# A change to a kernel

A Trainium2 kernel in raw Bass. Each change is traced through the code before it is run; then its result is given, and at the end why.

## The inputs

The reference program's inputs, by name, type and shape:

~~~text
L0_attn_x: float32 [8, 256, 128]
L0_attn_Wz: float32 [128, 128]
L0_attn_bz: float32 [128]
L0_attn_Wh: float32 [128, 128]
L0_attn_bh: float32 [128]
L0_ffn_Wqkv: float32 [6, 128, 3072]
L0_ffn_q_scale: float32 [6, 64]
L0_ffn_k_scale: float32 [6, 64]
L0_ffn_Wo: float32 [6, 1024, 128]
L0_ffn_ln_g: float32 [6, 128]
L0_ffn_ln_b: float32 [6, 128]
L0_ffn_W1: float32 [6, 128, 682]
L0_ffn_b1: float32 [6, 682]
L0_ffn_W2: float32 [6, 341, 128]
L0_ffn_b2: float32 [6, 128]
L1_attn_Wqa: float32 [128, 64]
L1_attn_Wqb: float32 [64, 128]
L1_attn_Wkva: float32 [128, 32]
L1_attn_Wkvb: float32 [32, 64]
L1_attn_Wout: float32 [128, 128]
L1_attn_bout: float32 [128]
L1_ffn_W1: float32 [8, 128, 512]
L1_ffn_b1: float32 [8, 512]
L1_ffn_W2: float32 [8, 512, 128]
L1_ffn_b2: float32 [8, 128]
L1_ffn_Wg: float32 [128, 8]
L1_ffn_bg: float32 [8]
~~~

## The kernel

This version passes the check below. Parts that the changes do not touch are left out, as marked.

~~~python
import math
from contextlib import ExitStack
import numpy as np
import concourse.bass as bass
from concourse import mybir
from concourse.bass import ds
F32 = mybir.dt.float32
BF16 = mybir.dt.bfloat16
I32 = mybir.dt.int32
U32 = mybir.dt.uint32
ALU = mybir.AluOpType
ACT = mybir.ActivationFunctionType
AX = mybir.AxisListType
P = 128
D = 128
NB, SEQ = 8, 256
NT = SEQ // P
DEPTH = 6
HEADS, DH = 16, 64
INNER = HEADS * DH
WIN = 32
NWT = P // WIN
NW = SEQ // WIN
HH = HEADS // 2
QK_SCALE = 8.0
HP = HH // 2
UPB = NT * 2
# ... lines 28 to 39 left out
NEG = -1e30
MAGIC = float(0x5F3759DF)
NR_STEPS = 11
CONST_COLS = {}
_at = 0
for _name, _n in (("ident", P), ("rot", NT * 4 * DH), ("rope", 2 * SEQ), ("rowmask", GRP), ("zsel", P), ("iota", NE),
                  ("band", 512), ("bandsel", NT * P), ("causal", NT * 512)):
    CONST_COLS[_name] = (_at, _at + _n)
    _at += _n
CONST_N = _at
class Signal:
    def __init__(self, sem, per=1, credit=0):
        self.sem, self.per, self.credit = sem, per, credit
    def after(self, n, k=None):
        return (n + self.credit) * self.per + (self.per if k is None else k) if self.per > 1 else n + self.credit + 1
    def start(self, eng):
        if self.credit:
            eng.sem_inc(self.sem, self.credit * self.per)
def steps(eng, count, lag):
    for s in range(lag):
        yield s, (lambda d, s=s: s >= d)
    with eng.Fori(lag, count) as s:
        yield s, (lambda d: True)
    for s in range(count, count + lag):
        yield s, (lambda d, s=s: s - d < count)
def mixed_kernel(nc, A, out):
    with ExitStack() as ctx:
        def sb(name, shape, dt=F32):
            return ctx.enter_context(nc.sbuf_tensor(name, shape, dt))
        def sig(name, per=1, credit=0):
            return Signal(ctx.enter_context(nc.semaphore(name)), per, credit)
        bank = [ctx.enter_context(nc.psum_tensor(f"bank{i}", [P, 512], F32)) for i in range(8)]
        const = sb("const", [P, CONST_N])
        def cst(name):
            a, b = CONST_COLS[name]
            return const[:, a:b]
# ... lines 76 to 83 stand in the diff
        uT = sb("uT", [P, NB * SEQ])
        lnin = sb("lnin", [P, SEQ])
        lns = sb("lns", [P, SEQ])
        lnk = sb("lnk", [P, NT, P])
        lnx = sb("lnx", [P, NT, P])
        lnst = sb("lnst", [P, NT, 6])
        lnmv = sb("lnmv", [P, NT, 2])
        lnve = sb("lnve", [P, NT])
        lny = sb("lny", [P, NT])
        xnF = sb("xnF", [P, SEQ])
        xnT = xnF[:, 0:SEQ]
        wzh = sb("wzh", [P, 2, D])
        bzh = sb("bzh", [P, 2])
        wqkv = sb("wqkv", [P, 3 * INNER])
        wo = sb("wo", [P, HEADS // 2, D])
        qks = sb("qks", [P, 4, DH])
        rot = sb("rot_t", [P, NT, 4, DH])
        xs = sb("xs", [P, SEQ])
        sq = sb("sq", [P, HEADS, DH])
        sqh = sb("sqh", [P, HEADS, DH // 2])
        ss = sb("ss", [P, UPB, HEADS])
        rn = sb("rn", [P, UPB, HEADS])
        nt_ = sb("nt", [P, 2 * HEADS])
        mhalf = sb("mhalf", [P, HEADS])
        t1 = sb("t1", [P, 2, HH, DH])
# ... lines 109 to 115 stand in the diff
        mx = sb("mx", [P, 2, HH])
        pr = sb("pr", [P, 2, HH, 2 * WIN])
        psm = sb("psm", [P, 2, HH])
        rinv = sb("rinv", [P, 2, HH])
        pT = sb("pT", [P, HP, P])
        ob = sb("ob", [P, 2, HH, DH])
        attT = sb("attT", [P, HEADS // 2, SEQ])
        w1 = sb("w1", [P, 2 * FF])
        w2 = sb("w2", [P, FC, D])
        lngb = sb("lngb", [P, 2])
        b1c = sb("b1c", [P, 2, FC])
        b2c = sb("b2c", [P, 1])
        gs = sb("gs", [P, FC, SEQ])
        hT = sb("hT", [P, FC, SEQ])
        wqa, wqb, wkva = sb("wqa", [P, QL]), sb("wqb", [QL, 2, P]), sb("wkva", [P, KVL])
        wkvn, wkb, wvb = sb("wkvn", [KVL, KVH, QD, 2]), sb("wkb", [KVL, 2, P]), sb("wvb", [KVL, KVH * QD])
        woutp, boutc = sb("woutp", [P, GRP, D]), sb("boutc", [P, 1])
        cqa, ckva = sb("cqa", [QL, SEQ]), sb("ckva", [KVL, SEQ])
        cq, ck = sb("cq", [P, SEQ]), sb("ck", [P, SEQ])
        cvn = sb("cvn", [P, NT, KVH, QD])
        cvp = sb("cvp", [P, NT, KVH, 32])
        zsel = cst("zsel")
        ZK = GRP * P // 32
        crs = sb("crs", [P, NT, 2, ZK])
        cmx, cnb = sb("cmx", [P, GRP]), sb("cnb", [P, 3, GRP])
        late = kBD[:, :, :, :, :].rearrange("p h q e k -> p (h q e k)")
        ckm = late[:, 0:1024].rearrange("p (j k) -> p j k", j=GRP)
        ct = late[:, 2048:3072].rearrange("p (m k) -> p m k", m=2)
        cp = late[:, 3072:4608].rearrange("p (g k) -> p g k", g=3)
        cpT = [vS[:, i].rearrange("p e q d -> p (e q d)") for i in range(UPB)] + [t1[:, i].rearrange("p h d -> p (h d)") for i in range(2)]
        NTB = len(cpT)
        cos_ = t2[:, :, :, :].rearrange("p m h d -> p m (h d)")
        late = attT[:, :, :].rearrange("p c k -> p (c k)")
# ... lines 149 to 174 left out
        cast_done = sig("cast_done")
# ... lines 176 to 196 left out
        qt_mm, kt_mm, s_mm = (sig(x, credit=4) for x in ("qt_mm", "kt_mm", "s_mm"))
        pt_mm, o_mm, ot_mm = (sig(x, credit=4) for x in ("pt_mm", "o_mm", "ot_mm"))
        y_mm = sig("y_mm", credit=6)
        q_sq, k_sq, v_ev = (sig(x, credit=2) for x in ("q_sq", "k_sq", "v_ev"))
        qt_ev, kt_ev, p_exp, pt_ev, ot_ev = (sig(x, credit=4) for x in ("qt_ev", "kt_ev", "p_exp", "pt_ev", "ot_ev"))
        q_mul, k_mul = sig("q_mul", credit=2), sig("k_mul", credit=2)
        s_max, p_sum, p_inv, o_norm = (sig(x, credit=4) for x in ("s_max", "p_sum", "p_inv", "o_norm"))
        ss_red, nr = sig("ss_red", credit=4), sig("nr", per=NR_STEPS)
        u_res = sig("u_res", credit=6)
        sq_half, q_add, k_add, q_norm, k_norm = (sig(x, credit=2) for x in ("sq_half", "q_add", "k_add", "q_norm", "k_norm"))
        v_dma = [sig(f"v_dma{j}", per=16 * (10 if j % NT == 0 else 8), credit=1) for j in range(UPB)]
        h_mm, f_mm = sig("h_mm", per=FC), sig("f_mm")
        g_act, h_mul = sig("g_act", per=FC), sig("h_mul", per=FC, credit=2)
        f_res = sig("f_res", credit=NB)
# ... lines 211 to 225 left out
        credited = {
            "pe": (ln_t1, ln_t2, q_mm, k_mm, v_mm, qt_mm, kt_mm, s_mm, pt_mm, o_mm, ot_mm, y_mm,
                   lat_mm, c_pq, c_pk, c_pv, c_s, c_pt, c_o, c_z, c_y, e_down),
            "act": (ln_out, ln_tok, q_sq, k_sq, v_ev, qt_ev, kt_ev, p_exp, pt_ev, ot_ev,
                    cv_ev, lat_ev, c_oev, c_exp, c_ptev, e_gelu),
            "dve": (ln_in, ln_st, ln_mv, ln_stats, q_mul, k_mul, s_max, p_sum, p_inv, o_norm,
                    ss_red, u_res, h_mul, f_res,
                    c_mq, c_mk, c_max, c_nb, c_rz, c_nrm, c_res, e_acc),
            "pool": (tabs, ln_ve, ln_rs, sq_half, q_add, k_add, q_norm, k_norm, c_cq, c_ck, c_cv),
# ... lines 235 to 259 left out
        def wide_rsqrt(pool, w):
            pool.wait_ge(w_mv.sem, w_mv.after(w))
            pool.tensor_scalar(wve[:, :], wmv[:, :, 1], EPS, 1.0, ALU.add, ALU.mult).then_inc(w_ve.sem, 1)
# ... lines 263 to 269 left out
        def wide_out(act, w, g, bank_, dst):
            act.wait_ge(w_back.sem, w_back.after(NGR * w + g))
            act.activation(dst[:, g * GW:(g + 1) * GW], bank_[:, :], ACT.Copy).then_inc(w_out.sem, 1)
# ... lines 273 to 278 left out
        def ln_keep(act, i, src):
            act.wait_ge(ln_t1.sem, ln_t1.after(i))
            act.wait_ge(ln_stats.sem, ln_stats.after(i - 1))
            act.activation(lnk[:, :, :].rearrange("p t d -> p (t d)"), src, ACT.Copy).then_inc(ln_tok.sem, 1)
# ... lines 283 to 299 left out
        def ln_rsqrt(pool, i):
# ... lines 301 to 303 left out
            pool.tensor_scalar(lnve[:, :], lnmv[:, :, 1], EPS, 1.0, ALU.add, ALU.mult).then_inc(ln_ve.sem, 1)
# ... lines 305 to 330 left out
        F_Q, F_T, F_S, F_P, F_O = 0, 2, 3, 4, 5
        def units(eng):
            for i, live in flow(eng):
                for j in range(UPB + 1):
                    def has(lag, j=j, live=live):
                        return (j - lag) % (UPB + 1) < UPB and live((lag - j + UPB) // (UPB + 1))
                    def unit(lag, i=i, j=j):
                        slot, it = (j - lag) % (UPB + 1), i - (lag - j + UPB) // (UPB + 1)
                        return it, slot, UPB * it + slot
                    yield i, j, live, has, unit
        def layers_pe(pe):
            for i, j, live, has, unit in units(pe):
                if j == UPB and live(2):
# ... lines 344 to 346 left out
                    for c in range(FC):
                        if c == 0:
                            pe.wait_ge(q_sq.sem, q_sq.after(UPB * i + UPB - 1) if live(0) else q_sq.after(UPB * NI - 1))
                            pe.wait_ge(h_mul.sem, h_mul.after(m - 1))
                        if c == 1:
                            pe.wait_ge(k_mul.sem, k_mul.after(UPB * i + UPB - 1) if live(0) else k_mul.after(UPB * NI - 1))
                        if c == 2:
                            pe.wait_ge(u_res.sem, u_res.after(UPB * (i - 1) + UPB - 1) if live(1) else u_res.after(UPB * NI - 1))
# ... lines 355 to 358 left out
                if has(F_Q):
                    _, _, n = unit(F_Q)
                    h, t = j // NT, j % NT
                    xt = xs[:, t * P:(t + 1) * P]
                    if j == 0:
                        pe.wait_ge(xs_in.sem, xs_in.after(i))
                        if live(3):
                            pe.wait_ge(h_mul.sem, h_mul.after(i - 3))
                    if t == 0:
                        pe.wait_ge(ld_qkv[h].sem, ld_qkv[h].after(i >> 3))
                    pe.wait_ge(q_sq.sem, q_sq.after(n - 1))
                    pe.matmul(bank[0][:, :], xt, wqkv[:, h * 512:(h + 1) * 512], start=True, stop=True).then_inc(q_mm.sem, 1)
                    pe.wait_ge(k_mul.sem, k_mul.after(n - 1))
                    pe.matmul(bank[1][:, :], xt, wqkv[:, INNER + h * 512:INNER + (h + 1) * 512],
                              start=True, stop=True).then_inc(k_mm.sem, 1)
                if j == 1 and live(2):
                    pe.wait_ge(qt_ev.sem, qt_ev.after(UPB * (i - 1) + 3) if live(1) else qt_ev.after(UPB * NI - 1))
                    ln_turn_in(pe, i - 2, lns, bank[3][:, 0:SEQ])
                if j == 2 and live(3):
                    m = i - 3
                    pe.wait_ge(ld_down.sem, ld_down.after(m >> 3))
                    pe.wait_ge(h_mul.sem, h_mul.after(m))
                    pe.wait_ge(p_exp.sem, p_exp.after(UPB * (i - 1) + 3) if live(1) else p_exp.after(UPB * NI - 1))
                    for c in range(FC):
                        mm = pe.matmul(bank[5][:, 0:SEQ], w2[0:FSZ[c], c, :], hT[0:FSZ[c], c, :], start=(c == 0), stop=(c == FC - 1))
                    mm.then_inc(f_mm.sem, 1)
                if j == 3 and live(2):
                    pe.wait_ge(pt_ev.sem, pt_ev.after(UPB * (i - 1) + 3) if live(1) else pt_ev.after(UPB * NI - 1))
                    ln_turn_out(pe, i - 2, bank[6][:, 0:SEQ])
                if has(F_Q):
                    pe.wait_ge(v_ev.sem, v_ev.after(n - 1))
                    if j > 0 and live(1):
                        _, _, o = unit(F_O)
# ... lines 392 to 412 stand in the diff
                    if has(F_T):
                        _, _, nt = unit(F_T)
                        pe.wait_ge(kt_ev.sem, kt_ev.after(nt - 1))
                    else:
                        pe.wait_ge(kt_ev.sem, kt_ev.after(UPB * (i - 1) + 3) if live(1) else kt_ev.after(UPB * NI - 1))
                    for p in range(HP):
                        mm = pe.transpose(bank[4][:, p * P:(p + 1) * P],
                                          ob[:, slot % 2, 2 * p:2 * p + 2, :].rearrange("q h k -> q (h k)"), ident)
                    mm.then_inc(ot_mm.sem, 1)
                if has(F_P):
                    _, slot, n = unit(F_P)
                    pe.wait_ge(p_exp.sem, p_exp.after(n))
                    pe.wait_ge(pt_ev.sem, pt_ev.after(n - 1))
                    if j == 4 and live(2):
                        pe.wait_ge(ln_out.sem, ln_out.after(i - 2))
                    for p in range(HP):
                        mm = pe.transpose(bank[6][:, p * P:(p + 1) * P],
                                          pr[:, slot % 2, 2 * p:2 * p + 2, :].rearrange("q h k -> q (h k)"), ident)
                    mm.then_inc(pt_mm.sem, 1)
                if has(F_T):
                    _, slot, n = unit(F_T)
                    pe.wait_ge(q_norm.sem, q_norm.after(n))
                    pe.wait_ge(qt_ev.sem, qt_ev.after(n - 1))
                    if j == 2 and live(2):
                        pe.wait_ge(ln_tok.sem, ln_tok.after(i - 2))
                    for p in range(HP):
                        mm = pe.transpose(bank[3][:, p * P:(p + 1) * P], qr[:, slot, p * P:(p + 1) * P], ident)
                    mm.then_inc(qt_mm.sem, 1)
                    pe.wait_ge(k_norm.sem, k_norm.after(n))
                    if has(F_O):
                        _, _, no = unit(F_O)
                        pe.wait_ge(ot_ev.sem, ot_ev.after(no))
                    elif live(1):
                        pe.wait_ge(ot_ev.sem, ot_ev.after(UPB * (i - 1) + 3))
                    for p in range(HP):
# ... lines 448 to 453 stand in the diff
                    pe.wait_ge(pt_ev.sem, pt_ev.after(n))
                    pe.wait_ge(v_dma[slot].sem, v_dma[slot].after(it))
                    pe.wait_ge(o_norm.sem, o_norm.after(n - 1))
                    for p in range(HP):
                        for w in range(NWT):
                            mm = pe.matmul(bank[7][w * WIN:(w + 1) * WIN, p * P:(p + 1) * P],
                                           pT[:, p, w * WIN:(w + 1) * WIN], vBD[:, h, t * NWT + w, :, p, :],
                                           start=True, stop=True)
                    mm.then_inc(o_mm.sem, 1)
                if has(F_O):
                    it, slot, n = unit(F_O)
                    h, t = slot // NT, slot % NT
                    if t == 0:
                        pe.wait_ge(ld_wo[h].sem, ld_wo[h].after(it >> 3))
                    pe.wait_ge(ot_ev.sem, ot_ev.after(n))
                    if has(F_Q):
                        _, _, nq = unit(F_Q)
                        pe.wait_ge(v_ev.sem, v_ev.after(nq))
                    else:
                        pe.wait_ge(u_res.sem, u_res.after(n - 1))
                        if j == 0 and live(3):
                            pe.wait_ge(h_mul.sem, h_mul.after(i - 3))
                    for c in range(HP):
                        mm = pe.matmul(bank[2][:, 0:P], wo[:, h * HP + c, :], attT[:, h * HP + c, t * P:(t + 1) * P],
# ... lines 478 to 483 stand in the diff
                    act.preload_act_table(ACT.Gelu)
                    for c in range(FC):
                        act.wait_ge(h_mm.sem, h_mm.after(m, c + 1))
                        act.activation(gs[0:FSZ[c], c, :], bank[c][0:FSZ[c], SEQ:2 * SEQ], ACT.Gelu,
                                       bias=b1c[0:FSZ[c], 1, c:c + 1]).then_inc(g_act.sem, 1)
                    act.preload_act_table(ACT.Exp)
                if has(F_Q):
                    _, _, n = unit(F_Q)
# ... lines 492 to 499 stand in the diff
                    m = i - 2
                    act.wait_ge(ld_up.sem, ld_up.after(m >> 3))
                    act.wait_ge(ln_t2.sem, ln_t2.after(m))
                    act.activation(xnF[:, :], bank[6][:, 0:SEQ], ACT.Identity, bias=lngb[:, 1:2],
                                   scale=lngb[:, 0:1]).then_inc(ln_out.sem, 1)
                if has(F_Q):
                    act.wait_ge(v_mm.sem, v_mm.after(n))
                    act.wait_ge(v_dma[j].sem, v_dma[j].after(i - 1))
                    act.activation(vS[:, j, :, :, :].rearrange("p e q d -> p q e d"),
                                   bank[2][:, :].rearrange("p (q e d) -> p q e d", e=2, d=DH), ACT.Copy).then_inc(v_ev.sem, 1)
                if has(F_O):
                    _, slot, n = unit(F_O)
                    h, t = slot // NT, slot % NT
                    act.wait_ge(ot_mm.sem, ot_mm.after(n))
                    act.activation(attT[:, h * HP:(h + 1) * HP, t * P:(t + 1) * P],
                                   bank[4][:, :].rearrange("p (a b) -> p a b", a=HP), ACT.Copy).then_inc(ot_ev.sem, 1)
                if has(F_P):
# ... lines 517 to 522 stand in the diff
                    for hd in range(HH):
# ... lines 524 to 539 stand in the diff
            y = rn[:, 2 * pair:2 * pair + 2, :].rearrange("p u h -> p (u h)")
            k = 0
            def link(ins):
                nonlocal k
                k += 1
                ins.then_inc(nr.sem, 1)
                if k < NR_STEPS:
                    dve.wait_ge(nr.sem, nr.after(c, k))
            dve.wait_ge(ss_red.sem, ss_red.after(UPB * i + 2 * pair + 1))
            link(dve.tensor_scalar(v, v, 1e-24, None, ALU.max))
            link(dve.tensor_scalar(y.bitcast(I32), v.bitcast(I32), -0.5, MAGIC, ALU.mult, ALU.add))
            for _ in range(3):
                link(dve.tensor_tensor(nt_[:, :], y, y, ALU.mult))
                link(dve.scalar_tensor_tensor(out=nt_[:, :], in0=nt_[:, :], scalar=-0.5, in1=v, op0=ALU.mult, op1=ALU.mult))
                link(dve.scalar_tensor_tensor(out=y, in0=nt_[:, :], scalar=1.5, in1=y, op0=ALU.add, op1=ALU.mult))
        def layers_dve(dve):
            for i, j, live, has, unit in units(dve):
                if j in (2, 4) and live(0):
                    pair_norms(dve, i, j // 2 - 1)
                if has(F_Q):
                    _, _, n = unit(F_Q)
                    t = j % NT
                    if j == 0:
                        dve.wait_ge(tabs.sem, tabs.after(i))
                    for m, (mm, mul, add) in enumerate(((q_mm, q_mul, q_add), (k_sq, k_mul, k_add))):
                        src = bank[m][:, :].rearrange("p (h d) -> p h d", d=DH)
                        swp = bank[m][:, :].rearrange("p (h s d) -> p h s d", h=HH, s=2)[:, :, ::-1, :]
                        tab = rot[:, t, 2 * m:2 * m + 2, :]
                        dve.wait_ge(mm.sem, mm.after(n))
                        dve.wait_ge(add.sem, add.after(n - 1))
                        dve.tensor_tensor(t1[:, m], src, tab[:, 0, :].unsqueeze(1).broadcast_to([P, HH, DH]), ALU.mult)
# ... lines 571 to 581 stand in the diff
                    dve.wait_ge(p_exp.sem, p_exp.after(n))
                    dve.tensor_reduce(psm[:, par, :], pr[:, par], AX.X, ALU.add).then_inc(p_sum.sem, 1)
                    dve.wait_ge(p_sum.sem, p_sum.after(n))
                    dve.reciprocal(rinv[:, par, :], psm[:, par, :]).then_inc(p_inv.sem, 1)
                if j == 2 and live(3):
                    m = i - 3
                    u = uT[:, seq_cols(m & 7)]
# ... lines 589 to 598 stand in the diff
                        dve.wait_ge(g_act.sem, g_act.after(m, c + 1))
# ... lines 600 to 609 stand in the diff
                    dve.wait_ge(o_mm.sem, o_mm.after(n))
                    dve.wait_ge(p_inv.sem, p_inv.after(n))
                    dve.tensor_tensor(ob[:, par], bank[7][:, :].rearrange("p (h d) -> p h d", h=HH),
                                      rinv[:, par, :].unsqueeze(2).broadcast_to([P, HH, DH]), ALU.mult).then_inc(o_norm.sem, 1)
                if has(F_O):
                    it, slot, n = unit(F_O)
                    u = uT[:, seq_cols(it & 7, P, slot % NT * P)]
                    dve.wait_ge(u_res.sem, u_res.after(n - NT))
                    dve.wait_ge(y_mm.sem, y_mm.after(n))
                    dve.tensor_tensor(u, u, bank[2][:, 0:P], ALU.add).then_inc(u_res.sem, 1)
        def turn_tables(pool, i):
            pool.wait_ge(ld_rot.sem, ld_rot.after(i >> 3))
            pool.wait_ge(k_mul.sem, k_mul.after(UPB * i - 1))
            for t in range(NT):
                ins = pool.tensor_tensor(rot[:, t], rot_base[:, t], qks[:, :, :], ALU.mult)
            ins.then_inc(tabs.sem, 1)
        def layers_pool(pool):
            pool.wait_ge(w_out.sem, w_out.after(2 * NGR - 1))
            pool.wait_ge(zeroed_dve.sem, 1)
            shifted_copy(pool, xs, 0, xs_part, 0).then_inc(xs_in.sem, 1)
            turn_tables(pool, 0)
            for i, j, live, has, unit in units(pool):
                if j == UPB and live(1):
                    m = i - 1
                    pool.wait_ge(u_res.sem, u_res.after(UPB * m + UPB - 1))
                    pool.wait_ge(ln_t1.sem, ln_t1.after(m - 1))
                    hold(pool)
                    shifted_copy(pool, lns, m & 7, ln_part, m).then_inc(ln_in.sem, 1)
                if j == UPB and live(-1):
                    pool.wait_ge(v_mm.sem, v_mm.after(UPB * i + UPB - 1))
                    pool.wait_ge(f_res.sem, f_res.after(i + 1 - NB))
                    hold(pool)
                    shifted_copy(pool, xs, (i + 1) & 7, xs_part, i + 1).then_inc(xs_in.sem, 1)
                if j == 2 and live(2):
                    ln_rsqrt(pool, i - 2)
                if has(F_T):
                    it, slot, n = unit(F_T)
                    pool.wait_ge(nr.sem, nr.after(2 * it + slot // 2))
                    for r, add, norm, half in ((qr, q_add, q_norm, 0), (kr, k_add, k_norm, 1)):
                        x = r[:, slot].rearrange("p (h d) -> p h d", d=DH) if half == 0 else r[:, slot]
                        pool.wait_ge(add.sem, add.after(n))
                        pool.tensor_tensor(x, x, rn[:, slot, half * HH:(half + 1) * HH].unsqueeze(2).broadcast_to([P, HH, DH]),
                                           ALU.mult).then_inc(norm.sem, 1)
                if has(F_Q):
                    _, slot, n = unit(F_Q)
                    pool.wait_ge(q_mul.sem, q_mul.after(n))
                    pool.tensor_tensor(qr[:, slot].rearrange("p (h d) -> p h d", d=DH), t1[:, 0], t2[:, 0], ALU.add).then_inc(q_add.sem, 1)
                    pool.wait_ge(q_sq.sem, q_sq.after(n))
                    pool.wait_ge(ss_red.sem, ss_red.after(n - 1))
                    pool.tensor_tensor(sqh[:, :, :], sq[:, :, 0:DH // 2], sq[:, :, DH // 2:], ALU.add).then_inc(sq_half.sem, 1)
                    pool.wait_ge(k_mul.sem, k_mul.after(n))
                    pool.tensor_tensor(kr[:, slot], t1[:, 1], t2[:, 1], ALU.add).then_inc(k_add.sem, 1)
                if j == UPB and live(-1):
                    turn_tables(pool, i + 1)
        def value_moves(h, t, j):
            for e in range(2):
                base = 64 * e
                for w in range(t * NWT, (t + 1) * NWT + 1):
                    lo = w * WIN - WIN
                    a, b = max(lo, t * P), min(lo + 2 * WIN, (t + 1) * P)
# ... lines 670 to 673 left out
        def load_rot(sp, layer):
            half = DH // 2
            sp.wait_ge(tabs.sem, tabs.after(layer * NB - 1))
            hold(sp)
            for m, name in ((0, "L0_ffn_q_scale"), (2, "L0_ffn_k_scale")):
                v = load_row(layer, name)
                sp.dma_start(qks[:, m, :], v.broadcast_to([P, DH])).then_inc(ld_rot.sem, 16)
                sp.dma_start(qks[:, m + 1, 0:half], v[:, half:DH].broadcast_to([P, half])).then_inc(ld_rot.sem, 16)
                sp.dma_start(qks[:, m + 1, half:DH], v[:, 0:half].broadcast_to([P, half])).then_inc(ld_rot.sem, 16)
        def load_qkv(sp, layer, h):
            sp.wait_ge(v_mm.sem, v_mm.after((layer * NB - 1) * UPB + 2 * h + 1))
# ... lines 685 to 688 left out
        def load_wo(sp, layer, h):
            sp.wait_ge(y_mm.sem, y_mm.after((layer * NB - 1) * UPB + 2 * h + 1))
            hold(sp)
            v = load_row(layer, "L0_ffn_Wo").rearrange("l (c p) n -> p (l c) n", p=P)
            sp.dma_start(wo[:, h * HP:(h + 1) * HP, :], v[:, h * HP:(h + 1) * HP, :]).then_inc(ld_wo[h].sem, 16)
# ... lines 694 to 705 left out
        def load_down(sp, layer):
            sp.wait_ge(f_res.sem, f_res.after(layer * NB - 1))
# ... lines 708 to 713 left out
        def layer_sp(sp, layer, last):
            def moves(i, *slots):
                for j in slots:
                    n = i * UPB + j
# ... lines 718 to 807 left out
        def gru_act(act):
# ... lines 809 to 812 left out
            def keep(g):
                act.wait_ge(w_turn.sem, w_turn.after(g))
                act.activation(xtok[:, g * TG:(g + 1) * TG, :].rearrange("p t d -> p (t d)"), bank[4 + g][:, :],
                               ACT.Copy).then_inc(w_keep.sem, 1)
# ... lines 817 to 827 left out
        def gru_dve(dve):
# ... lines 829 to 838 left out
            def scan(g):
# ... lines 840 to 842 left out
                dve.tensor_scalar(za, zs, -1.0, 1.0, ALU.mult, ALU.add).then_inc(gru_a.sem, 1)
                dve.scalar_tensor_tensor(out=zb, in0=bank[2 * (g % 2) + 1][:, :], scalar=bzh[:, 1:2], in1=zs,
                                         op0=ALU.add, op1=ALU.mult).then_inc(gru_b.sem, 1)
# ... lines 846 to 849 left out
                for q in range(GW // SEQ):
                    c = slice(q * SEQ, (q + 1) * SEQ)
                    ins = dve.tensor_tensor_scan(hs[:, c], za[:, c], zb[:, c], 0.0, ALU.mult, ALU.add)
# ... lines 853 to 855 left out
                dve.tensor_tensor(x, x, hs, ALU.add).then_inc(gru_res.sem, 1)
# ... lines 857 to 876 left out
        def lat_pe(pe):
            pe.wait_ge(ld_tail.sem, 16 * TAIL_LOADS)
            pe.wait_ge(cast_done.sem, 4)
            pe.wait_ge(cswap.sem, 2)
            pe.wait_ge(f_res.sem, f_res.after(DEPTH * NB - 1))
            low, high = bank[0][:, 0:SEQ], bank[0][:, SEQ:2 * SEQ]
            for s, live in steps(pe, NB, 2):
                for g in range(NG):
                    if live(1):
# ... lines 886 to 895 left out
                        pe.matmul(sc[:, :], cq[32 * r:32 * r + 32, t * P:(t + 1) * P], keys, start=True, stop=False,
                                  skip_group_check=True)
                        tri = causal[:, t, :].rearrange("p (h b k) -> p h b k", h=nh, b=nk)[:, :, nk - 1, :]
                        diag = sc[:, :].rearrange("p (h b k) -> p h b k", h=nh, b=nk)[:, :, nk - 1, :]
                        pe.matmul(diag, identb[:, :], tri, start=False, stop=True, skip_group_check=True).then_inc(c_s.sem, 1)
# ... lines 901 to 969 left out
        def lat_act(act):
            act.preload_act_table(ACT.Exp)
            for s, live in steps(act, NB, 2):
                for g in range(NG):
                    ok, lag, k = lagged(g, G_T, live)
                    if ok:
# ... lines 976 to 979 left out
                        act.activation(cpT[k % NTB], bank[3][:, :], ACT.Copy).then_inc(c_ptev.sem, 1)
# ... lines 981 to 990 left out
                    for t, slot in ((0, 7), (1, 3)):
                        c, ok = (s - 1, live(1)) if t == 0 else (s - 2, live(2))
                        if g == slot and ok:
                            act.wait_ge(c_o.sem, c_o.after(3 * c + 2 * t))
                            act.wait_ge(c_nrm.sem, c_nrm.after(2 * (c - 1) + t))
                            act.activation(cos_[:, t, :], obank[t][:, :], ACT.Copy).then_inc(c_oev.sem, 1)
                    if live(0):
                        if g == 0:
                            ln_keep(act, LN_C + s, bank[0][:, 0:SEQ])
                        if g == 6:
                            act.wait_ge(ln_t2.sem, ln_t2.after(LN_C + s))
                            act.wait_ge(lat_mm.sem, lat_mm.after(s - 1))
                            act.activation(xnT[:, :], bank[0][:, SEQ:2 * SEQ], ACT.Copy).then_inc(ln_out.sem, 1)
                        if g == 7:
# ... lines 1005 to 1007 left out
                            act.activation(cqa[:, :], bank[0][0:QL, 0:SEQ], ACT.Copy)
                            act.activation(ckva[:, :], bank[0][0:KVL, SEQ:2 * SEQ], ACT.Copy).then_inc(lat_ev.sem, 1)
                    if live(1) and g == 3:
# ... lines 1011 to 1013 left out
                        act.activation(cvn[:, :, :, :].rearrange("p t r d -> p (t r d)"), bank[2][:, 0:NT * KVH * QD],
                                       ACT.Copy).then_inc(cv_ev.sem, 1)
        def lat_dve(dve):
            dve.wait_ge(f_res.sem, f_res.after(DEPTH * NB - 1))
            dve.tensor_tensor(xT[:, :], xT[:, :], uT[:, :], ALU.add).then_inc(add_u.sem, 1)
            dve.wait_ge(add_u.sem, 1)
            dve.wait_ge(ld_tail.sem, 16 * TAIL_LOADS)
            for s, live in steps(dve, NB, 2):
                for g in range(NG):
# ... lines 1023 to 1026 left out
                    if live(1):
# ... lines 1028 to 1031 left out
                        dve.tensor_reduce(cmx[:, 0:nh], bank[5 + g % 3][:, :].rearrange("p (h k) -> p h k", h=nh), AX.X,
# ... lines 1033 to 1053 left out
                    if g == 11 and live(2):
                        c = s - 2
                        dve.wait_ge(c_y.sem, c_y.after(c))
                        dve.scalar_tensor_tensor(out=xT[:, seq_cols(c)], in0=bank[2][:, 0:SEQ], scalar=boutc[:, 0:1],
                                                 in1=xT[:, seq_cols(c)], op0=ALU.add, op1=ALU.add).then_inc(c_res.sem, 1)
# ... lines 1059 to 1067 left out
        def lat_pool(pool):
            pool.wait_ge(add_u.sem, 1)
            def prepare(s):
                def mask_keys(j, k0, k1):
                    pool.tensor_tensor(ckm[:, j:j + 2, k0:k1], ck[:, k0:k1].unsqueeze(1).broadcast_to([P, 2, k1 - k0]),
                                       cst("rowmask")[:, j:j + 2].unsqueeze(2).broadcast_to([P, 2, k1 - k0]),
                                       ALU.mult).then_inc(c_ckm.sem, 1)
                pool.wait_ge(c_mk.sem, c_mk.after(s))
                pool.tensor_tensor(ck[:, :], ct[:, 1, 0:SEQ], ct[:, 1, SEQ:], ALU.add).then_inc(c_ck.sem, 1)
# ... lines 1077 to 1079 left out
                pool.tensor_tensor(cq[:, 0:P], ct[:, 0, 0:P], ct[:, 0, SEQ:SEQ + P], ALU.add)
# ... lines 1081 to 1084 left out
                pool.tensor_tensor(cq[:, P:SEQ], ct[:, 0, P:SEQ], ct[:, 0, SEQ + P:], ALU.add).then_inc(c_cq.sem, 1)
# ... lines 1086 to 1138 left out
        def gate_act(act):
            for g in range(NGR):
                act.wait_ge(w_turn.sem, w_turn.after(NGR + g))
                act.activation(acc[:, g * GW:(g + 1) * GW], bank[g][:, :], ACT.Copy).then_inc(w_keep.sem, 1)
# ... lines 1143 to 1146 left out
            for g in range(NGR):
                act.wait_ge(d_wT.sem, d_wT.after(g))
                act.activation(dwT[:, g * GW:(g + 1) * GW], bank[4 + g][0:NE, :], ACT.Copy).then_inc(d_wTev.sem, 1)
        GATE_STEPS = 11
        def gate_dve(dve):
# ... lines 1152 to 1166 left out
            link(dve.tensor_tensor(dlg[:, :, :], bank[0][:, 0:TILES * NE].rearrange("p (t e) -> p t e", t=TILES),
                                   bgb[:, :].unsqueeze(1).broadcast_to([P, TILES, NE]), ALU.add))
# ... lines 1169 to 1177 left out
            link(dve.tensor_scalar(dden[:, :], dexp[:, :], 1.0, None, ALU.add))
            link(dve.reciprocal(dp[:, 0, :], dden[:, :]))
            link(dve.tensor_tensor(dp[:, 1, :], dexp[:, :], dp[:, 0, :], ALU.mult))
            for m in range(2):
                ins = dve.tensor_tensor(dw[:, m], cst("iota").unsqueeze(1).broadcast_to([P, TILES, NE]),
# ... lines 1183 to 1187 left out
            link(dve.tensor_tensor(wA[:, :, :], dw[:, 0], dw[:, 1], ALU.add))
            for g in range(NGR):
                a = acc[:, g * GW:(g + 1) * GW]
                dve.wait_ge(d_b2.sem, d_b2.after(g))
                dve.tensor_tensor(a, a, bank[g][:, :], ALU.add).then_inc(d_acc.sem, 1)
# ... lines 1193 to 1229 left out
        def experts_dve(dve):
            dve.wait_ge(d_acc.sem, d_acc.after(NGR - 1))
            for s, e, first, second, n in expert_slots(dve):
                if second:
# ... lines 1234 to 1237 left out
                    for t in range(NT):
# ... lines 1239 to 1242 left out
                        a = acc[:, seq_cols(b, P, t * P)]
                        ins = dve.scalar_tensor_tensor(out=a, in0=bank[4 + pe_e % 2][:, t * P:(t + 1) * P], scalar=w, in1=a,
                                                       op0=ALU.mult, op1=ALU.add)
                    ins.then_inc(e_acc.sem, 1)
        block = ctx.enter_context(nc.Block())
        @block.sync
        def _(sp):
            for x in credited["sp"]:
                x.start(sp)
            sp.dma_start(const[:, :], A["const"]).then_inc(ld_const.sem, 16)
            sp.dma_start(xtok[:, :, :], A["L0_attn_x"].rearrange("b (t p) d -> p (b t) d", p=P)).then_inc(ld_x.sem, 16)
            for m, (w, b) in enumerate((("L0_attn_Wz", "L0_attn_bz"), ("L0_attn_Wh", "L0_attn_bh"))):
                sp.dma_start(wzh[:, m, :], A[w]).then_inc(ld_gru.sem, 16)
                sp.dma_start(bzh[:, m:m + 1], A[b].rearrange("(p o) -> p o", o=1), allow_slow_non_contiguous=True).then_inc(ld_gru.sem, 16)
            tail_loads(sp)
            layers_sp(sp)
            sp.wait_ge(y_mm.sem, y_mm.after(DEPTH * NB * UPB - 1))
            sp.dma_start(w1e, A["L1_ffn_W1"].rearrange("e p f -> p e f")).then_inc(ld_exp.sem, 16)
            sp.dma_start(w2e, A["L1_ffn_W2"].rearrange("e (c p) d -> p e c d", p=P)).then_inc(ld_exp.sem, 16)
            lat_sp(sp)
            with sp.Fori(0, NB) as b:
                sp.wait_ge(e_acc.sem, e_acc.after(NE * b + NE - 1))
                hold(sp)
                sp.dma_start(out[ds(b, 1)].rearrange("b (t p) d -> p (b t) d", p=P),
                             acc[:, seq_cols(b)].rearrange("p (t d) -> p t d", t=NT)).then_inc(st_out.sem, 16)
            sp.wait_ge(st_out.sem, 16 * NB)
        @block.gpsimd
        def _(pool):
            for x in credited["pool"]:
                x.start(pool)
            pool.memset(vBD[:, 0], 0.0).then_inc(zeroed.sem, 1)
            pool.memset(vBD[:, 1], 0.0).then_inc(zeroed.sem, 1)
            pool.memset(mhalf[:, :], -0.5).then_inc(exp_set.sem, 1)
# ... lines 1276 to 1283 stand in the diff
            layers_pool(pool)
            lat_pool(pool)
            wide_rsqrt(pool, 2)
        @block.scalar
        def _(act):
            for x in credited["act"]:
                x.start(act)
            gru_act(act)
            act.wait_ge(zeroed_dve.sem, 1)
            act.preload_act_table(ACT.Exp)
            layers_act(act)
            lat_act(act)
            gate_act(act)
            experts_act(act)
        @block.vector
        def _(dve):
            for x in credited["dve"]:
                x.start(dve)
            dve.memset(kBD[:, :, :, :, :], 0.0)
            dve.memset(woutp[:, :, :], 0.0)
            dve.memset(cvp[:, :, :, :], 0.0)
            dve.memset(lns[:, 0:1], 0.0)
            dve.memset(xs[:, 0:1], 0.0).then_inc(zeroed_dve.sem, 1)
            dve.wait_ge(zeroed_dve.sem, 1)
            dve.memset(cvp[:, :, :, QD:QD + 1], 1.0)
            gru_dve(dve)
            swap_weights(dve)
            layers_dve(dve)
            lat_dve(dve)
            gate_dve(dve)
            experts_dve(dve)
        @block.tensor
        def _(pe):
            for x in credited["pe"]:
                x.start(pe)
            gru_pe(pe)
            pe.wait_ge(cast_done.sem, 4)
# ... lines 1321 to 1325 left out
def constants():
# ... lines 1327 to 1332 left out
    half = np.arange(0, DH, 2, dtype=f32)
    inv_freq = (f32(1.0) / f32(10000.0) ** (half / f32(DH))).astype(f32)
    tok = np.arange(SEQ, dtype=f32)
    freqs = (tok[:, None] * inv_freq[None, :]).astype(np.float64)
    base = ((half + f32(0.4 * DH)) / f32(1.4 * DH)).astype(np.float64)
    power = ((tok - SEQ // 2) / f32(WIN // 2)).astype(np.float64)
    scale = base[None, :] ** power[:, None]
    cos, sin = np.cos(freqs), np.sin(freqs)
    rot = np.zeros((SEQ, 4, DH))
# ... lines 1342 to 1344 left out
    put("rot", rot.reshape(NT, P, 4, DH).transpose(1, 0, 2, 3).astype(f32))
# ... lines 1346 to 1354 left out
    i, j = np.arange(WIN)[:, None], np.arange(2 * WIN)[None, :]
    band = np.where((i <= j) & (j <= i + WIN), 0.0, NEG)
    edge = np.where(j < WIN, NEG, 0.0) + 0.0 * i
    put("band", np.tile(np.concatenate([band, edge], 0), (1, HH)).astype(f32))
    sel = np.zeros((2 * WIN, NT, P), f32)
    for w in range(NWT):
        sel[np.arange(WIN), :, w * WIN + np.arange(WIN)] = 1.0
    sel[WIN + np.arange(WIN), 0, np.arange(WIN)] = 1.0
    put("bandsel", sel)
# ... lines 1364 to 1383 left out
~~~

## The check

Each version is built for the chip and then run in the instruction-level simulator with its race detector on. The run must end, and the outputs must be finite and agree with the reference within bounds. A version can fail by a data race, a semaphore race, a deadlock, NaN or inf, wrong values, a read of memory that it has not written, or a refusal by the build. The simulator fills memory that was never written with NaN and refuses most reads of bytes that still belong to an earlier tile. The race detector takes semaphore waits and drains, with what follows from them, as order. Queue order serves between TensorE's matmuls and transposes, except in the row-tile case below; on another engine it does not order a compute instruction's write after an earlier compute instruction's read, whatever the distance. It also counts as data races, when nothing orders them, two engines on one PSUM bank and 32-partition quadrant, reads included; two matmuls from different row tiles of one tiling mode into one bank and quadrant; and two Pool instructions in which different Q7 cores both read or both write the same 16 partitions, the cores being counted from each operand's start partition. A wait on an engine's compute instruction covers its earlier compute instructions. Most reads of SBUF or PSUM bytes last written under another tensor's name are refused, padding included.

## Change 1, to the kernel above

~~~diff
--- before.py
+++ after.py
@@ -76,8 +76,8 @@
         ident = cst("ident")
         rot_base = cst("rot").rearrange("p (t k d) -> p t k d", t=NT, k=4)
         rope = cst("rope")
-        bandrhs = sb("bandrhs", [2 * WIN, 512], BF16)
-        bandsel = sb("bandsel", [2 * WIN, NT, P], BF16)
+        bandrhs = sb("bandrhs", [P, 512], BF16)
+        bandsel = sb("bandsel", [P, NT, P], BF16)
         causal = sb("causal", [P, NT, 512], BF16)
         identb = sb("identb", [P, P], BF16)
         xT = sb("xT", [P, NB * SEQ])
@@ -109,7 +109,7 @@
         t2 = sb("t2", [P, 2, HH, DH])
         qr = sb("qr", [P, UPB, HH * DH])
         kr = sb("kr", [P, UPB, HH, DH])
-        qT = sb("qT", [P, HP, P])
+        qT = sb("qT", [P, 2, HP, P])
         kBD = sb("kBD", [P, 2, HP, 2, WIN + SEQ])
         vS = sb("vS", [P, UPB, 2, HP, DH])
         vBD = sb("vBD", [P, 2, NW, 2, HP, DH])
@@ -392,21 +392,6 @@
                         pe.wait_ge(u_res.sem, u_res.after(o - 1))
                     pe.matmul(bank[2][:, :], xt, wqkv[:, 2 * INNER + h * 512:2 * INNER + (h + 1) * 512],
                               start=True, stop=True).then_inc(v_mm.sem, 1)
-                if has(F_S):
-                    _, slot, n = unit(F_S)
-                    h, t = slot // NT, slot % NT
-                    pe.wait_ge(kt_ev.sem, kt_ev.after(n))
-                    pe.wait_ge(p_exp.sem, p_exp.after(n - 1))
-                    if j == 3 and live(3):
-                        pe.wait_ge(f_res.sem, f_res.after(i - 3))
-                    pe.matmul(bank[5][:, :], bandsel[:, t, :], bandrhs[:, :], start=True, stop=False, skip_group_check=True)
-                    for p in range(HP):
-                        for w in range(NWT):
-                            k0 = (t * NWT + w) * WIN
-                            mm = pe.matmul(bank[5][w * WIN:(w + 1) * WIN, p * P:(p + 1) * P],
-                                           qT[:, p, w * WIN:(w + 1) * WIN], kBD[:, h, p, :, k0:k0 + 2 * WIN],
-                                           start=False, stop=True, skip_group_check=True)
-                    mm.then_inc(s_mm.sem, 1)
                 if has(F_O):
                     _, slot, n = unit(F_O)
                     pe.wait_ge(o_norm.sem, o_norm.after(n))
@@ -448,6 +433,21 @@
                         mm = pe.transpose(bank[4][:, p * P:(p + 1) * P],
                                           kr[:, slot, 2 * p:2 * p + 2, :].rearrange("q h k -> q (h k)"), ident)
                     mm.then_inc(kt_mm.sem, 1)
+                if has(F_S):
+                    _, slot, n = unit(F_S)
+                    h, t = slot // NT, slot % NT
+                    pe.wait_ge(kt_ev.sem, kt_ev.after(n))
+                    pe.wait_ge(p_exp.sem, p_exp.after(n - 1))
+                    if j == 3 and live(3):
+                        pe.wait_ge(f_res.sem, f_res.after(i - 3))
+                    pe.matmul(bank[5][:, :], bandsel[:, t, :], bandrhs[:, :], start=True, stop=False, skip_group_check=True)
+                    for p in range(HP):
+                        for w in range(NWT):
+                            k0 = (t * NWT + w) * WIN
+                            mm = pe.matmul(bank[5][w * WIN:(w + 1) * WIN, p * P:(p + 1) * P],
+                                           qT[:, slot % 2, p, w * WIN:(w + 1) * WIN], kBD[:, h, p, :, k0:k0 + 2 * WIN],
+                                           start=False, stop=True, skip_group_check=True)
+                    mm.then_inc(s_mm.sem, 1)
                 if has(F_P):
                     it, slot, n = unit(F_P)
                     h, t = slot // NT, slot % NT
@@ -478,6 +478,9 @@
                                        start=(c == 0), stop=(c == HP - 1))
                     mm.then_inc(y_mm.sem, 1)
         def layers_act(act):
+            def square_q(n):
+                act.wait_ge(q_mul.sem, q_mul.after(n))
+                act.activation(sq[:, 0:HH, :], bank[0][:, :].rearrange("p (h d) -> p h d", d=DH), ACT.Square).then_inc(q_sq.sem, 1)
             for i, j, live, has, unit in units(act):
                 if j == UPB and live(2):
                     m = i - 2
@@ -492,8 +495,8 @@
                     act.wait_ge(k_mm.sem, k_mm.after(n))
                     act.wait_ge(sq_half.sem, sq_half.after(n - 1))
                     act.activation(sq[:, HH:, :], bank[1][:, :].rearrange("p (h d) -> p h d", d=DH), ACT.Square).then_inc(k_sq.sem, 1)
-                    act.wait_ge(q_mul.sem, q_mul.after(n))
-                    act.activation(sq[:, 0:HH, :], bank[0][:, :].rearrange("p (h d) -> p h d", d=DH), ACT.Square).then_inc(q_sq.sem, 1)
+                    if j != 2:
+                        square_q(n)
                 if j == 1 and live(2):
                     ln_keep(act, i - 2, bank[3][:, 0:SEQ])
                 if j == 3 and live(2):
@@ -517,6 +520,18 @@
                     _, _, n = unit(F_P)
                     act.wait_ge(pt_mm.sem, pt_mm.after(n))
                     act.activation(pT[:, :, :].rearrange("p a b -> p (a b)"), bank[6][:, :], ACT.Copy).then_inc(pt_ev.sem, 1)
+                if has(F_Q) and j == 2:
+                    square_q(unit(F_Q)[2])
+                if has(F_T):
+                    _, slot, n = unit(F_T)
+                    h, t = slot // NT, slot % NT
+                    act.wait_ge(qt_mm.sem, qt_mm.after(n))
+                    act.activation(qT[:, slot % 2].rearrange("p a b -> p (a b)"), bank[3][:, :], ACT.Copy).then_inc(qt_ev.sem, 1)
+                    act.wait_ge(kt_mm.sem, kt_mm.after(n))
+                    for e in range(2):
+                        ins = act.activation(kBD[64 * e:64 * e + 64, h, :, e, WIN + t * P:WIN + (t + 1) * P],
+                                             bank[4][64 * e:64 * e + 64, :].rearrange("p (a b) -> p a b", a=HP), ACT.Copy)
+                    ins.then_inc(kt_ev.sem, 1)
                 if has(F_S):
                     _, slot, n = unit(F_S)
                     act.wait_ge(s_max.sem, s_max.after(n))
@@ -524,16 +539,6 @@
                         ins = act.activation(pr[:, slot % 2, hd, :], bank[5][:, hd * 64:(hd + 1) * 64], ACT.Exp,
                                              bias=mx[:, slot % 2, hd:hd + 1])
                     ins.then_inc(p_exp.sem, 1)
-                if has(F_T):
-                    _, slot, n = unit(F_T)
-                    h, t = slot // NT, slot % NT
-                    act.wait_ge(qt_mm.sem, qt_mm.after(n))
-                    act.activation(qT[:, :, :].rearrange("p a b -> p (a b)"), bank[3][:, :], ACT.Copy).then_inc(qt_ev.sem, 1)
-                    act.wait_ge(kt_mm.sem, kt_mm.after(n))
-                    for e in range(2):
-                        ins = act.activation(kBD[64 * e:64 * e + 64, h, :, e, WIN + t * P:WIN + (t + 1) * P],
-                                             bank[4][64 * e:64 * e + 64, :].rearrange("p (a b) -> p a b", a=HP), ACT.Copy)
-                    ins.then_inc(kt_ev.sem, 1)
         def pair_norms(dve, i, pair):
             c = 2 * i + pair
             v = ss[:, 2 * pair:2 * pair + 2, :].rearrange("p u h -> p (u h)")
@@ -571,11 +576,6 @@
                         dve.tensor_tensor(t2[:, m].rearrange("p h (s d) -> p h s d", s=2), swp,
                                           tab[:, 1, :].rearrange("p (s d) -> p s d", s=2).unsqueeze(1).broadcast_to([P, HH, 2, DH // 2]),
                                           ALU.mult).then_inc(mul.sem, 1)
-                if has(F_S):
-                    _, slot, n = unit(F_S)
-                    dve.wait_ge(s_mm.sem, s_mm.after(n))
-                    dve.tensor_reduce(mx[:, slot % 2, :], bank[5][:, :].rearrange("p (h k) -> p h k", h=HH), AX.X, ALU.max,
-                                      negate=True).then_inc(s_max.sem, 1)
                 if has(F_P):
                     _, slot, n = unit(F_P)
                     par = slot % 2
@@ -589,10 +589,6 @@
                     dve.wait_ge(f_mm.sem, f_mm.after(m))
                     dve.scalar_tensor_tensor(out=u, in0=bank[5][:, 0:SEQ], scalar=b2c[:, 0:1], in1=u,
                                              op0=ALU.add, op1=ALU.add).then_inc(f_res.sem, 1)
-                if has(F_Q):
-                    _, slot, n = unit(F_Q)
-                    dve.wait_ge(sq_half.sem, sq_half.after(n))
-                    dve.tensor_reduce(ss[:, slot, :], sqh[:, :, :], AX.X, ALU.add).then_inc(ss_red.sem, 1)
                 if j == UPB and live(2):
                     m = i - 2
                     for c in range(FC):
@@ -600,10 +596,19 @@
                         dve.scalar_tensor_tensor(out=hT[0:FSZ[c], c, :], in0=bank[c][0:FSZ[c], 0:SEQ],
                                                  scalar=b1c[0:FSZ[c], 0, c:c + 1], in1=gs[0:FSZ[c], c, :],
                                                  op0=ALU.add, op1=ALU.mult).then_inc(h_mul.sem, 1)
+                if has(F_Q):
+                    _, slot, n = unit(F_Q)
+                    dve.wait_ge(sq_half.sem, sq_half.after(n))
+                    dve.tensor_reduce(ss[:, slot, :], sqh[:, :, :], AX.X, ALU.add).then_inc(ss_red.sem, 1)
                 if j == 1 and live(2):
                     ln_moments(dve, i - 2)
                 if j == 2 and live(2):
                     ln_normalise(dve, i - 2)
+                if has(F_S):
+                    _, slot, n = unit(F_S)
+                    dve.wait_ge(s_mm.sem, s_mm.after(n))
+                    dve.tensor_reduce(mx[:, slot % 2, :], bank[5][:, :].rearrange("p (h k) -> p h k", h=HH), AX.X, ALU.max,
+                                      negate=True).then_inc(s_max.sem, 1)
                 if has(F_P):
                     _, slot, n = unit(F_P)
                     par = slot % 2
@@ -1276,8 +1281,8 @@
             pool.wait_ge(exp_set.sem, 1)
             wide_rsqrt(pool, 0)
             pool.wait_ge(ld_const.sem, 16)
-            pool.tensor_copy(bandrhs[:, :], cst("band")[0:2 * WIN, :]).then_inc(cast_done.sem, 1)
-            pool.tensor_copy(bandsel[:, :, :], cst("bandsel")[0:2 * WIN, :].rearrange("p (t q) -> p t q", t=NT)).then_inc(cast_done.sem, 1)
+            pool.tensor_copy(bandrhs[:, :], cst("band")).then_inc(cast_done.sem, 1)
+            pool.tensor_copy(bandsel[:, :, :], cst("bandsel").rearrange("p (t q) -> p t q", t=NT)).then_inc(cast_done.sem, 1)
             pool.tensor_copy(causal[:, :, :], cst("causal").rearrange("p (t q) -> p t q", t=NT)).then_inc(cast_done.sem, 1)
             pool.tensor_copy(identb[:, :], ident).then_inc(cast_done.sem, 1)
             wide_rsqrt(pool, 1)
~~~

### Trace

1. Hunks in order.
 - `bandrhs` and `bandsel` grow from 64 to 128 partitions.
 - `qT` becomes `[P, 2, HP, P]`.
 - PE: the scores block (F_S; bank 5, `kt_ev`, `p_exp`, `f_res` in, `s_mm` out) moves from behind the V matmul to behind the F_T transposes, and reads `qT[:, slot % 2]`.
 - ACT: `square_q` is split out; at j == 2 it runs after `pt_ev`.
 - ACT: F_T (banks 3, 4; `qT`, `kBD`) now precedes F_S (`pr`).
 - DVE: `ss_red` moves below the `h_mul` loop, and the `s_max` reduce (bank 5, `mx`) moves below the layer-norm pieces.
 - Pool: the two casts take all 128 rows.

2. Band operands. Is anything unwritten or non-zero in rows 64 to 127? `sp.dma_start(const[:, :], A["const"])` fills all partitions, and PE waits `cast_done` >= 4 before the layers. `cst("band")` is [128, 512] and `cst("bandsel")` splits into [128, 2, 128], so shapes match. The body of `put` is left out. The value of the product rests on rows 64 up being zero there; the old slices show that only 64 rows carry data. The matmul now contracts 128 rows, as do the score matmuls behind it. Row tiles within bank 5 therefore agree.

3. Space. Allocations reserve all partitions, so the band tensors cost nothing new. `qT` grows by 2048 bytes per partition. Several allocations are in left-out lines, so the total cannot be formed.

4. Schedule by step j (UPB = 4, period 5). F_Q has slot j. F_T has slots none at j=1 and 0,1,2 at j=2,3,4, then 3 at j=0. F_S has slots 0,1 at j=3,4 and 2,3 at j=0,1. F_P has slot 0 at j=4 and 1,2,3 at j=0,1,2. F_O has slots 0 to 3 at j=0 to 3. As n = 4·it + slot, slot % 2 equals n % 2, so consecutive units alternate `qT` halves across the idle slot too.

5. `qT`. PE order is now T(n+1), S(n). ACT writes half (n+1)%2 while S(n) reads half n%2, which are different bytes. `qt_ev(n+2)` rewrites S(n)'s half. It waits `qt_mm(n+2)`, issued after S(n) on PE, and the Trainium skill's TensorE page states that matmuls complete in program order. S(n) waits `kt_ev(n)`, which follows the `qT` write on ACT and so covers it.

6. `kBD`. Can `kt_ev(n+1)` overwrite what S(n) is reading, now that T precedes S? The old order forbade the overlap in time; the new one allows it.
 - Slot 0 (h=0, t=0): S reads k0 = 0, 32, 64, 96, each 64 wide, so columns 0 to 159. `kt_ev` of slot 1 writes `WIN + t * P` = 160 to 287. Disjoint.
 - Slot 1: reads 128 to 287 of h=0, while slot 2 writes h=1.
 - Slot 2: reads 0 to 159 of h=1; slot 3 writes 160 to 287.
 - Slot 3: S at j=1, where no T exists. The next write, slot 0 at j=2, is h=0 and its T follows S on PE.
 - Next rewrite of h=1, t=0 is n+3 after slot 3: its `kt_mm` follows S(slot 3) on PE.
 The overlap in time never becomes an overlap in bytes.

7. Bank 5. S(n) waits `p_exp(n-1)`, and `p_exp(n-1)` waited for `s_max(n-1)`, so both readers are done. The down projection at j=2 waits `p_exp` of slot 3, which ACT issues at j=1; no S runs at j=2. S at j=3 keeps `f_res.after(i - 3)`, signalled by DVE at j=2.

8. Write after read on the moved pieces.
 - `mx`: `s_max(n)` waits `s_mm(n)`, and S(n) waited `p_exp(n-1)`, hence `p_exp(n-2)` has read the same half.
 - `pr`: `p_exp(n)` waits `s_max(n)`, later on DVE than `p_sum(n-2)`, and through `s_mm(n)` later than the transposes of n-2.
 - `psm`: `p_sum(n)` waits `p_exp(n)`, hence `s_max(n)`, which follows the reciprocal of n-2.
 - `rinv`: its write waits `p_sum(n)`, which is behind `o_norm(n-2)`.
 - `ss`: `ss_red(n)` waits `sq_half(n)`, which waited `ss_red(n-1)`; the reads by `pair_norms` of that slot's earlier values lie before it.

9. Late `square_q` at j=2. Bank 0 is read by DVE and then by ACT: `q_mul.after(n)` stays in front. `sq[:, 0:HH]` is rewritten after the `sq_half(n-1)` wait already made for `k_sq`. Pool's `sq_half` waits `q_sq(n)`, behind `k_sq(n)` on ACT. PE's next bank 0 matmul waits `q_sq(n-1)`. Slot 2 always has F_Q at j=2, so each n is counted once.

10. Deadlock at j=2. Does anything before `square_q` on ACT need it? `v_ev` needs `v_mm`, whose PE predecessors want `q_sq` and `k_mul` of j=1, `h_mul` of the previous j=4, and `u_res` of j=1. `ot_ev` needs `o_norm` of slot 2 (DVE, j=1). `pt_ev` needs `p_exp` of slot 3 (ACT, j=1). None wants this step's `q_sq`. Pool's F_T precedes its F_Q and needs `nr`, from `pair_norms` on `ss_red` of slot 1 at j=1. The chain then runs `q_sq`, `sq_half`, `ss_red`, and DVE proceeds.

11. Deadlock at j=3, 4, 0, 1. ACT's T evacuation needs PE's T, which needs `q_norm` (Pool, before F_Q) and `ot_ev(no)`, earlier on ACT. PE's S needs `kt_ev` and `p_exp` from earlier steps. `s_max` sits behind `ss_red`, which needs `q_sq`, issued early on ACT in this step. At j=4 `s_max` sits behind `h_mul`, fed by `g_act` at ACT's start and by PE's up projection; no F_Q exists at j=4, so `ss_red` is absent. At j=1 `ln_moments` lies in front of `s_max`; its wait lines are left out, but `ln_turn_in` and `ln_keep` both precede the score work on their engines. `p_exp` is last on ACT, and of ACT's signals PE's later PV block waits only for `pt_ev(n)`, issued before. No cycle forms.

12. First and last trips. In step 0, `has` skips units that are not live; S(0) at j=3 waits `kt_ev(0)` from j=2 and the credited `p_exp(-1)`. In the tail, S of the last slot 3 runs at j=1 with no T, and its waits are already met. Name reuse: `n`, `slot` and `h` are re-read by `unit(...)` in each following block, and the V matmul uses F_Q's `n` and `h` before any rebind. `unit(F_Q)[2]` is the right index.

13. Weighing. No certain fault was met. The riskiest new access is `kBD` being written by ACT for unit n+1 while S(n) reads it; `WIN + t * P` against `k0:k0 + 2 * WIN` keeps the columns apart. The remaining doubts are the unseen rows of `put`, the unseen space total and the unseen layer-norm waits. The forecast is that the version passes.

Verdict before the run: it passes the check (chance of passing: 86 in 100).

### Result

The version failed with a data race.

~~~text
PsumBankConflict: PSUM bank conflict (core 0): PE WRITE(bank4) and the earlier Activation READ(bank4) both use PSUM bank 4, partitions 0-31, and nothing orders them: the earlier instruction is Activation instruction #27 and engine PE is only synchronized with Activation instructions through #26.
Prior Instruction I-1521 : ACT Activation wait:S[kt_mm]>=5 out=[dt.float32@kBD_set+32:[[4608, 64], [576, 4], [1, 128]]] in=[dt.float32@bank4_set:[[512, 64], [1, 512]], 0, 1, 0] func=ActivationFunctionType.Copy 
Current Instruction I-4769 :  PE Matmult wait:S[k_norm]>=4 out=[dt.float32@bank4_set:[[512, 128], [1, 128]]] in=[dt.float32@const_set:[[3084, 128], [1, 128]], dt.float32@kr_set+512:[[2048, 128], [1, 128]]] start_tensor_calc=True stop_tensor_calc=True is_transpose=True tile_size=(128, 128) tile_position=(0, 0) 
~~~

## Trying a fix

PE's write of `bank4` clashes with an earlier ACT read of it. `k_norm` has credit 2, so PE's `k_norm` >= 4 is `k_norm.after(1)`: the K transposes of unit 1, step j == 3 of the first trip. `kt_mm` has credit 4, so ACT's `kt_mm` >= 5 is unit 0: its e = 0 copy from bank 4 into `kBD`, #27. PE's wait `qt_ev.after(n - 1)` reaches only the `qT` copy in front, #26. With no F_O unit live yet, `kt_ev.after(nt - 1)` in that block is skipped. The F_S block used to stand before F_T and waited `kt_ev.after(0)` there; moving it down behind F_T took that order away. The K transposes must wait for `kt_ev` of the previous unit themselves. Placed there, the wait holds with or without F_O, also at j == 4, and the moved scores block stays.

~~~diff
--- before.py
+++ after.py
@@ -425,4 +425,5 @@
                     mm.then_inc(qt_mm.sem, 1)
                     pe.wait_ge(k_norm.sem, k_norm.after(n))
+                    pe.wait_ge(kt_ev.sem, kt_ev.after(n - 1))
                     if has(F_O):
                         _, _, no = unit(F_O)
~~~

Every write of bank 4 by the K transposes now follows both halves of the previous evacuation. For unit 0 the wait asks for 4, which the credit supplies. For later units ACT issues that `kt_ev` in an earlier step, fed by transposes PE has already issued, so no cycle arises. `kt_ev` has one producer, so counts stay unchanged. The remaining risk is a second fault hidden by this early one, such as a left-out wait or the unseen rows of `put`; passing is likely. Chance of passing: 88 in 100.

The patched version passed the check.

The run confirms that the added wait cures the race and that the check finds no second fault behind it; the patched version was not run on a chip. The patch keeps every moved block. It gives up no overlap by the printed order: elsewhere the F_O block's `kt_ev.after(nt - 1)`, or at j=4 the `p_exp` wait of F_P, already orders the same copies. No other printed place needs mending.

## Why change 1 failed

The rule, stated in the check and on the Trainium skill's PSUM page, is that two engines need an order on one PSUM bank and quadrant. Before the change, the wait of S(0) emptied bank 4 ahead of T(1).

A chip can be harmed: the PSUM page gives `PSUM_COLLISION` with wrong reads if the accesses overlap, and an early transpose would overwrite unread K data.

The trace in hindsight. No step checked bank 4, though step 1 listed "banks 3, 4". Step 7 checked bank 5 only. Step 6 asked the nearest question, "The old order forbade the overlap in time; the new one allows it", but followed only the `kBD` columns. It did not look at the PSUM bank that the early T writes, and so did not list what the moved `kt_ev.after(n)` had also protected.

The printed code showed it. At i=0, j=3 `has(F_O)` and `live(1)` are both false, so `ot_ev` is not waited for either, and `ln_tok` belongs to j=2. F_P is absent as well. The F_Q waits in front, and those on `q_norm` and `k_norm`, reach ACT no later than `q_sq(2)`, which is ahead of the `kBD` copies; `qt_ev(0)` reaches only the `qT` copy. None reaches `kt_ev(0)`.

Step 11's claim that ACT's T evacuation needs PE's T, "which needs `q_norm` (Pool, before F_Q) and `ot_ev(no)`", held for `ot_ev(no)` only where F_O exists; that slip forms no cycle and did not cause the race. Step 13's choice of `kBD` as the riskiest access, and its forecast of a pass, were wrong, because bank 4 was left without an order.

To carry over. When a block with a wait moves behind another block on the same engine, list the memory that the block now in front reads or writes, PSUM banks included. For each piece, find which remaining order covers the other engine's last conflicting access (on a PSUM bank and quadrant, any access), on the trips where optional blocks such as F_O are absent too.
